# A change to a kernel

A Trainium2 kernel in raw Bass. Each change is traced through the code before it is run; then its result is given, and at the end why.

## The inputs

The reference program's inputs, by name, type and shape:

~~~text
x: float32 [4, 512, 512]
fside_BxS2xS2_0: float32 [4, 512, 512]
ctx_1024: float32 [4, 512, 256]
L0_attn_in_proj_weight: float32 [2048, 512]
L0_attn_conv1d_weight: float32 [1024, 1, 4]
L0_attn_x_proj_weight: float32 [160, 1024]
L0_attn_dt_proj_weight: float32 [1024, 128]
L0_attn_dt_proj_bias: float32 [1024]
L0_attn_A_log: float32 [1024, 16]
L0_attn_D: float32 [1024]
L0_attn_out_proj_weight: float32 [512, 1024]
L0_ffn_gate_w: float32 [16, 512]
L0_ffn_w1: float32 [16, 128, 512]
L0_ffn_w2: float32 [16, 512, 128]
L0_ffn_w3: float32 [16, 128, 512]
L0_ffn_ws_gate: float32 [512, 512]
L0_ffn_ws_up: float32 [512, 512]
L0_ffn_ws_down: float32 [512, 512]
L0_ffn_shared_gate_w: float32 [1, 512]
~~~

## The kernel

This version passes the check below. Parts that the changes do not touch are left out, as marked.

~~~python
from contextlib import ExitStack
import numpy as np
import concourse.bass as bass
from concourse import mybir
F32 = mybir.dt.float32
BF16 = mybir.dt.bfloat16
U32 = mybir.dt.uint32
ALU = mybir.AluOpType
ACT = mybir.ActivationFunctionType
AX = mybir.AxisListType
P = 128
B = 4
T = 512
D = 512
DI = 1024
NS = 16
DTR = 128
TAPS = 4
INT = 256
NE = 16
NSH = 4
TT = T // P
KD = D // P
NBLK = DI // P
UNITS = NBLK * NS
PAIRS = UNITS // 2
# ... lines 27 to 63 left out
TAIL = 8
LOGITS_AT = 2
ROUTE_AT = 5
ROUTE_EXP_AT = 6
ROUTE_PROB_AT = 8
RANK_AT = 14
# ... lines 70 to 85 stand in the diff
        def sb(name, shape, dt=F32):
            return ctx.enter_context(nc.sbuf_tensor(name, shape, dt))
        def sem(name):
            return ctx.enter_context(nc.semaphore(name))
        bc_dram = nc.dram_tensor("bc_dram", (2 * NS, T), F32, kind="Internal").ap()
        xs_dram = nc.dram_tensor("xs_dram", (ROUTED * P, D), F32, kind="Internal").ap()
# ... lines 92 to 102 left out
        dtb = sb("dtb", [P, NBLK])
# ... lines 104 to 110 left out
        x2 = sb("x2", [P, TT, D])
        x3T = sb("x3T", [P, KD, T])
        delta = sb("delta", [P, NBLK, T])
        u = sb("u", [P, NBLK, T])
        zg = sb("zg", [P, NBLK, T])
        BB = sb("BB", [P, NS, T])
        CB = sb("CB", [P, NS, T])
        du = sb("du", [P, 2, T])
# ... lines 119 to 121 left out
        xn = sb("xn", [P, TT, D])
        xT = sb("xT", [P, KD, T])
        hm = sb("hm", [P, 2, T])
        st = sb("st", [P, TT, 6])
        mv = sb("mv", [P, TT, 2])
        rstd = sb("rstd", [P, TT])
# ... lines 128 to 131 left out
        tw = sb("tw", [P, 2, TT])
# ... lines 133 to 140 left out
        guw = CB[:, 0:4, :]
        zb = BB[:, 4:8, :].rearrange("p a b -> p (a b)").bitcast(BF16)
        q_rows = [zb[:, 0:2048], zb[:, 2048:4096]]
        zb = CB[:, 4:8, :].rearrange("p a b -> p (a b)").bitcast(BF16)
        q_cols = [zb[:, 0:2048], zb[:, 2048:4096]]
        x1n = BB[:, 8:12, :]
        dnw = CB[:, 8:10, :].rearrange("p a (b i) -> p (a b) i", b=2)
        dnwT = CB[:, 10:12, :]
        hth = BB[:, 12:14, :].rearrange("p a (b i) -> p (a b) i", b=2)
# ... lines 150 to 155 stand in the diff
        xs = hm
        xsT = [xT[:, i, :].rearrange("p (k t) -> p k t", k=KD) for i in range(2)]
        ys = [xT[:, 2 + i, :] for i in range(2)]
        back = [[ew_up.rearrange("p s d -> p (s d)")[:, t * D:(t + 1) * D] for t in range(TT)],
# ... lines 160 to 174 left out
        sp_e = [pairs[:, i, :] for i in range(4)]
        sp_w = [late_pairs[:, i, :] for i in range(4)]
        sp_ln = [work[:, 4096 + i * T:4096 + (i + 1) * T] for i in range(4)]
        bank = [ctx.enter_context(nc.psum_tensor(f"bank{i}", [P, 512], F32)) for i in range(8)]
        acc = bank[0:4]
# ... lines 180 to 183 left out
        def rows_bank(r):
            return bank[1] if r < 2 else bank[0]
        def width(v):
            return TH if v < SHARED else P
        R = bank[4:7]
        Y = bank[7]
        S = {n: sem(n) for n in (
# ... lines 191 to 197 stand in the diff
            "x_res o_used xw_in var_ready rstd_ready xn_ready tr_done xc_ps s_arg s_pow diag_ready sbc_ps "
            "rinv_ready wdiag_ready mg_ready wsc_ps wsc_ready q_ready qT_ps qT_ready lin_ps h_ready hth_ready "
            "a_ready x3_ready lg_ps ex_arg ex_ready "
            "linkA linkAN linkLN linkX linkG linkO linkS").split()}
# ... lines 202 to 207 left out
        def wait(eng, name, value):
            if value > 0:
                eng.wait_ge(S[name], value)
        class Chain:
            def __init__(self, eng, name, base):
                self.eng, self.sem, self.base, self.n = eng, S[name], base, 0
            def mark(self, ins):
                self.n += 1
                ins.then_inc(self.sem, 1)
            def wait(self):
                self.eng.wait_ge(self.sem, self.base + self.n)
            def __call__(self, ins):
                self.mark(ins)
                self.wait()
# ... lines 222 to 225 left out
        def _(sp):
            def batch_x(b):
                return x[b].rearrange("(t p) d -> p t d", p=P)
            def load_x(b):
                if b >= 2:
                    sp.wait_ge(S["scattered"], 16 * 2 * TT * (b - 1))
                else:
                    wait(sp, "a_tr_done", TT * b)
                sp.dma_start(xn[:], batch_x(b)).then_inc(S["x_in"], 16)
            def weight(kind, b, i):
# ... lines 236 to 239 left out
                src = {"xi": w_in[i], "z": w_in[i + NBLK], "o": out_w[i]}[kind]
                sp.dma_start(wst[:, n % W_RING, :], src).then_inc(w_in_s[n % W_RING], 16)
# ... lines 242 to 244 left out
            def load_res(b):
                sp.wait_ge(S["dbu_ready"], PAIRS * b + PAIRS - 2)
                sp.dma_start(x1n, batch_x(b)).then_inc(S["x_res"], 16)
# ... lines 248 to 272 left out
            def load_up(be, w):
# ... lines 274 to 278 left out
                sp.dma_start(ew_up[:, n % UP_RING, :], expert(be, w)[:, 0:2 * D]).then_inc(up_in[n % UP_RING], 16)
            def load_down(be, w):
# ... lines 281 to 283 left out
                else:
                    wait(sp, "mix_done", 2 * TT * be)
                sp.dma_start(ew_dn[:, n % DOWN_RING, :], expert(be, w)[:, 2 * D:3 * D]
                             ).then_inc(down_in[n % DOWN_RING], 16)
            def load_rows(be, r):
# ... lines 289 to 291 left out
                elif be > 0:
                    sp.wait_ge(S["mix_done"], 2 * TT * be)
                sp.dma_start(xs[:, n % 2, :], xs_dram[r * P:(r + 1) * P, :]).then_inc(xs_in[n % 2], 16)
            def store_rows(be, r):
                n = ROUTED * be + r
                sp.wait_ge(S["y_ready"], n + 1)
                if r == 0:
                    wait(sp, "ys_back", 16 * 2 * TT * be)
                sp.dma_start(ys_dram[r * P:(r + 1) * P, :], ys[n % 2]).then_inc(ys_out[n % 2], 16)
            def load_first_experts(be):
                for w in range(UP_RING):
                    load_up(be, w)
                for w in range(DOWN_RING):
                    load_down(be, w)
            def load_experts(be):
# ... lines 307 to 312 left out
                sp.wait_ge(S["dl_ps"], NBLK * min(be + 2, B))
# ... lines 314 to 326 left out
            for dst, src in ((cw, conv_w), (dtb, dt_b), (dsk, d_skip), (A_sb, a_log), (xpw, xp_w),
                             (dtw, dt_w), (gatew, gate_w)):
                sp.dma_start(dst[:], src).then_inc(S["const_in"], 16)
# ... lines 330 to 336 stand in the diff
                bc_rows(b)
                wait(sp, "q_ready", 4 * TT * (b - 1) + 2 * TT)
                broadcast(b, 0)
                weights("z", b, 4, NBLK)
                wait(sp, "lin_ps", 2 * TT * b)
                broadcast(b, 1)
                weights("o", b, 0, 4)
                wait(sp, "linkO", 3 * TT * b)
# ... lines 345 to 350 stand in the diff
                    sp.wait_ge(S["zeros"], 1)
                    for r in range(ROUTED):
                        sp.dma_start(xs_dram[r * P:(r + 1) * P, :], x3T[:, 0, :]).then_inc(S["xs_zeroed"], 16)
                weights("o", b, 4, NBLK - 1)
                load_gate_up(b)
                if b + 1 < B:
# ... lines 357 to 364 left out
            sp.wait_ge(S["out_done"], 16 * B)
        @block.gpsimd
        def _(pool):
# ... lines 368 to 383 left out
            def power(ready, value, dst, src, exponent, done):
                pool.wait_ge(S[ready], value)
                nc.gpsimd.tensor_tensor(dst, src, exponent, ALU.pow).then_inc(S[done], 1)
            def head(a):
                power("a_var_ready", a + 1, rstd[:], mv[:, :, 1], halfpow[:, 1, :], "a_rstd_ready")
            def norm(l):
                power("var_ready", l + 1, rstd[:], mv[:, :, 1], halfpow[:, 1, :], "rstd_ready")
# ... lines 391 to 413 stand in the diff
                    pool.wait_ge(S["u_ready"], NBLK * b + j + 1)
                    wait(pool, "dbu_ready", PAIRS * b + NS // 2 * (j - 1))
                    nc.gpsimd.tensor_tensor(du[:, j % 2, :], delta[:, j, :], u[:, j, :], ALU.mult
                                            ).then_inc(S["du_ready"], 1)
                def chunk(k):
                    j, n0 = k // (NS // 2), 2 * (k % (NS // 2))
                    pool.wait_ge(S["du_ready"], NBLK * b + j + 1)
# ... lines 421 to 427 stand in the diff
                def pair(m):
                    lo, hi = prod[2 * (m % PAIR_SLOTS)], prod[2 * (m % PAIR_SLOTS) + 1]
                    pool.wait_ge(S["prod_done"], UNITS * b + 2 * m + 2)
                    nc.gpsimd.tensor_tensor(lo, lo, hi, ALU.add).then_inc(S["pair_ready"], 1)
                def scatter(i, t):
                    be = b - 1
                    if i == 0 and t == 0:
                        pool.wait_ge(S["route_done"], 2 * (be + 1))
                        pool.wait_ge(S["xn_ready"], TT * 2 * (be + 1))
# ... lines 437 to 441 left out
                    nc.gpsimd.indirect_dma_start(xs_dram[:, :], bass.IndirectOffsetOnAxis(ap=posi[:, i, t:t + 1], axis=0),
                                                 xn[:, t, :], None).then_inc(S["scattered"], 16)
                def gather(i, t):
# ... lines 445 to 451 left out
                    nc.gpsimd.indirect_dma_start(back[1 - i][t], None, ys_dram[:, :],
                                                 bass.IndirectOffsetOnAxis(ap=posi[:, i, t:t + 1], axis=0)
                                                 ).then_inc(S["ys_back"], 16)
                for k in range(PAIRS + TAIL):
                    if scan and k < PAIRS:
                        if k == 0:
                            du_block(0)
# ... lines 459 to 464 stand in the diff
                        for i in range(2):
                            for t in range(TT):
                                if k == SCATTER_AT + i:
                                    scatter(i, t)
                                if k == GATHER_AT + i:
# ... lines 470 to 479 left out
        def _(sc):
            def head(a, t):
                sc.wait_ge(S["a_tr_done"], TT * a + t + 1)
                if a > 1 and t == 0:
                    sc.wait_ge(S["gu_done"], VISITS * (a - 1))
                    for s in range(2):
                        sc.wait_ge(ys_out[s], 16 * ring_uses(a - 1, s))
                nc.scalar.copy(xT[:, :, t * P:(t + 1) * P],
                               bank[4 + t % 2][:, :].rearrange("p (k t) -> p k t", k=KD)).then_inc(S["xT_ready"], 1)
            def head_apply(a, t):
                sc.wait_ge(S["x_in"], 16 * (a + 1))
                sc.wait_ge(S["a_shift_ready"], a + 1)
                nc.scalar.activation(xn[:, t, :], xn[:, t, :], ACT.Identity, scale=rstd[:, t:t + 1],
                                     bias=shift[:, t:t + 1]).then_inc(S["a_xn_ready"], 1)
            def xi(a, m):
                ps = bank[6 + m % 2]
                sc.wait_ge(S["xi_ps"], NBLK * a + m + 1)
                if m < 2:
                    wait(sc, "down_done", VISITS * (a - 1))
                else:
                    sc.wait_ge(S["conv_done"], NBLK * a + m - 1)
                wait(sc, "y_done", NBLK * (a - 1) + m + 1)
# ... lines 502 to 504 left out
            def silu_x(a, m):
                sc.wait_ge(S["conv_done"], NBLK * a + m + 1)
                nc.scalar.activation(u[:, m, :], u[:, m, :], ACT.Silu).then_inc(S["u_ready"], 1)
            def z(a, m):
                sc.wait_ge(S["z_ps"], NBLK * a + m + 1)
                nc.scalar.activation(zg[:, m, :], bank[6 + m % 2][:, :], ACT.Silu).then_inc(S["z_ready"], 1)
            def bc_dt(a):
                sc.wait_ge(S["bc_ps"], a + 1)
                nc.scalar.copy(bcS, bank[4][0:2 * NS, :]).then_inc(S["bc_ready"], 1)
                sc.wait_ge(S["dt_ps"], a + 1)
                wait(sc, "mix_done", 2 * TT * (a - 1))
                nc.scalar.copy(dtT, bank[5][:, :]).then_inc(S["dt_ready"], 1)
            def softplus(a, group):
                ms = range(4 * group, 4 * group + 4)
# ... lines 519 to 535 stand in the diff
                             ew_up.rearrange("p s d -> p (s d)").rearrange("p (t d) -> p t d", t=TT)
                             ).then_inc(S["out_done"], 16)
            def scan_stage(b, scan, experts):
                def decay(c):
                    j, n, q = c // NS, c % NS, UNITS * b + c
                    if n == 0:
                        sc.wait_ge(S["delta_ready"], NBLK * b + j + 1)
                    wait(sc, "prod_done", q - RING + 1)
                    nc.scalar.activation(R[q % RING][:, :], delta[:, j, :], ACT.Exp, scale=A_sb[:, j, n:n + 1]
                                         ).then_inc(S["da_ready"], 1)
                def x3(i):
                    if i == 0:
                        sc.wait_ge(S["tr_done"], 2 * b)
                    nc.scalar.copy(x3T[:, i, :], acc[i][:, :]).then_inc(S["x3_ready"], 1)
                def router():
                    sc.wait_ge(S["ex_arg"], b)
                    nc.scalar.activation(pr[:, 0, :, :], pr[:, 0, :, :], ACT.Exp)
                    nc.scalar.activation(gm[:, 3, :], lg[:, :, NE], ACT.Exp, scale=-1.0).then_inc(S["ex_ready"], 1)
                def rows(r):
                    n = ROUTED * (b - 1) + r
                    sc.wait_ge(S["rows_ps"], n + 1)
                    if r >= 2:
                        sc.wait_ge(S["gu_done"], VISITS * (b - 1) + SHARED + r - 1)
                    nc.scalar.copy(xT[:, n % 2, :], rows_bank(r)[:, :]).then_inc(S["rows_ready"], 1)
                def tanh_g(v):
                    q, n = VISITS * (b - 1) + v, width(v)
                    sc.wait_ge(S["gu_done"], q + 1)
                    wait(sc, "t1_done", q - 1)
                    nc.scalar.activation(th[:, v % 2, 0:n], gu_bank(v)[:, 0:n], ACT.Tanh, scale=0.5
                                         ).then_inc(S["eth_ready"], 1)
                def y_rows(r):
                    n = ROUTED * (b - 1) + r
                    sc.wait_ge(S["down_done"], VISITS * (b - 1) + SHARED + r + 1)
                    if r >= 2:
                        sc.wait_ge(ys_out[n % 2], 16 * (ring_uses(b - 1, n % 2) + r // 2))
                    else:
                        sc.wait_ge(S["route_done"], 2 * b)
                    nc.scalar.copy(ys[n % 2], down_ps[1][:, :]).then_inc(S["y_ready"], 1)
                if scan:
                    sc.wait_ge(S["z_ready"], NBLK * (b + 1))
                    decay(0)
                    decay(1)
                for p in range(UNITS + TAIL):
# ... lines 579 to 593 left out
                                y_rows(r)
                    if scan and b + 1 < B:
# ... lines 596 to 601 stand in the diff
                for t in range(TT):
                    i = TT * side + t
                    nc.scalar.activation(src[:, t, :], src[:, t, :], ACT.Identity, scale=rr[:, 2, i:i + 1],
                                         bias=magic[:, 0:1]).then_inc(S["mg_ready"], 1)
            def weight_scales(m, layer):
                sc.wait_ge(S["wsc_ps"], 2 * m + layer + 1)
                nc.scalar.copy(wsc, acc[2][:, :]).then_inc(S["wsc_ready"], 1)
            def gates(m):
                for t in range(TT):
                    sc.wait_ge(S["h_ready"], TT * m + t + 1)
                    nc.scalar.activation(hth[:, t, :], x1n[:, t, 0:INT], ACT.Silu).then_inc(S["hth_ready"], 1)
            def phase1(a, m):
                if a is not None:
# ... lines 615 to 618 left out
                    if a == 0:
                        sc.wait_ge(S["const_in"], 16 * 7)
                        nc.scalar.activation(A_sb[:], A_sb[:], ACT.Exp).then_inc(S["a_exp"], 1)
# ... lines 622 to 625 left out
                    silu_x(a, 1)
                    for i in range(3, NBLK - 1):
                        xi(a, i)
# ... lines 629 to 634 stand in the diff
                if a is not None:
                    silu_x(a, NBLK - 2)
                    silu_x(a, NBLK - 1)
# ... lines 638 to 648 stand in the diff
                if a is not None:
                    softplus(a, 1)
                    for i in range(3, NBLK):
                        z(a, i)
# ... lines 653 to 660 stand in the diff
        @block.vector
        def _(ve):
# ... lines 663 to 665 left out
            def norm_stats(l, src, st, mv, var_ready, link):
                for t in range(TT):
                    link.mark(V.bn_stats(st[:, t, :], src[:, t, :]))
                link.wait()
                carrier()
                for t in range(TT):
                    link.mark(V.bn_aggr(mv[:, t, :], st[:, t, :]))
                link.wait()
                V.tensor_scalar(mv[:, :, 1], mv[:, :, 1], EPS_LN, None, ALU.add).then_inc(S[var_ready], 1)
                assert link.n == LINKS["LN"], ("LN", link.n)
            def norm_apply(l, src, dst, mv, rstd, var_ready, rstd_ready, xn_ready):
                ve.wait_ge(S[rstd_ready], l + 1)
                ve.wait_ge(S[var_ready], l + 1)
                for t in range(TT):
                    V.tensor_scalar(dst[:, t, :], src[:, t, :], mv[:, t, 0:1], rstd[:, t:t + 1],
                                    ALU.subtract, ALU.mult).then_inc(S[xn_ready], 1)
# ... lines 682 to 684 left out
            def head_shift(a):
                ve.wait_ge(S["a_rstd_ready"], a + 1)
                ve.wait_ge(S["a_var_ready"], a + 1)
                V.scalar_tensor_tensor(out=shift[:], in0=mv[:, :, 0], scalar=-1.0, in1=rstd[:],
                                       op0=ALU.mult, op1=ALU.mult).then_inc(S["a_shift_ready"], 1)
            linkA = [Chain(ve, "linkA", LINKS["A"] * a) for a in range(B)]
            def conv(a, m):
                link, xp = linkA[a], etm[:, m % 2, :]
                if m == 0:
                    link(V.memset(etm[:, :, 0:TAPS - 1], 0.0))
                ve.wait_ge(S["xpad_ready"], NBLK * a + m + 1)
                for j in range(TAPS - 1):
                    ins = V.scalar_tensor_tensor(out=u[:, m, :], in0=xp[:, j:j + T], scalar=cw[:, m, j:j + 1],
                                                 in1=u[:, m, :], op0=ALU.mult, op1=ALU.add)
# ... lines 699 to 726 stand in the diff
                    ve.wait_ge(S["da_ready"], q + 1)
                    ve.wait_ge(S["dbu_ready"], PAIRS * b + c // 2 + 1)
                    V.tensor_tensor_scan(R[q % RING][:, :], R[q % RING][:, :], dBu[:, c // 2 % CHUNK_SLOTS, c % 2, :],
                                         0.0, ALU.mult, ALU.add).then_inc(S["scan_done"], 1)
                def product(c):
                    n, q = c % NS, UNITS * b + c
# ... lines 733 to 738 stand in the diff
                    ve.wait_ge(S["nsum_done"], PAIRS * b + NS // 2 * (j + 1))
                    V.scalar_tensor_tensor(out=Y[:, :], in0=u[:, j, :], scalar=dsk[:, j:j + 1], in1=Y[:, :],
                                           op0=ALU.mult, op1=ALU.add).then_inc(S["linkS"], 1)
                    ve.wait_ge(S["linkS"], NBLK * b + j + 1)
                    V.tensor_tensor(zg[:, j, :], Y[:, :], zg[:, j, :], ALU.mult).then_inc(S["y_done"], 1)
                def expert_gate(v):
                    q, n = VISITS * (b - 1) + v, width(v)
                    ve.wait_ge(S["eth_ready"], q + 1)
                    wait(ve, "down_done", q - 1)
# ... lines 748 to 750 left out
                def expert_up(v):
                    q, n = VISITS * (b - 1) + v, width(v)
                    ve.wait_ge(S["t1_done"], q + 1)
                    V.tensor_tensor(eT[:, v % 2, 0:n], eT[:, v % 2, 0:n], gu_bank(v)[:, n:2 * n], ALU.mult
                                    ).then_inc(S["t2_done"], 1)
                def finish_shared(half):
                    ve.wait_ge(S["down_done"], VISITS * (b - 1) + NSH * (half + 1))
                    for i in range(TT // 2):
# ... lines 759 to 776 stand in the diff
                        scan_unit(p)
                    if scan and 1 <= p <= UNITS:
                        product(p - 1)
                    if scan and p >= NS + Y_BEHIND and p % NS == Y_BEHIND:
                        gated(p // NS - 1)
                    if experts:
# ... lines 783 to 794 left out
                                expert_up(v)
                        for half in range(2):
# ... lines 797 to 804 stand in the diff
                        if p == NORM_AT:
# ... lines 806 to 811 stand in the diff
                    self.x, self.w, self.wT = ((x1n, guw, guwT), (act, dnw, dnwT))[layer]
                    self.width = (D, INT)[layer]
                    self.kt = self.width // P
                    self.inv = (2, 7)[layer]
                def link(self, first):
                    done = COLUMN_LINKS + (sum(QUANT_LINKS[0]) if self.layer else 0) + sum(QUANT_LINKS[self.layer][:first])
                    return Chain(ve, "linkX", (COLUMN_LINKS + sum(map(sum, QUANT_LINKS))) * self.b + done)
                def reduce(self):
# ... lines 820 to 827 left out
                    link.wait()
# ... lines 829 to 832 left out
                def diag(self):
                    kt, link = self.kt, self.link(1)
                    ve.wait_ge(S["s_pow"], self.r + 1)
                    link(V.tensor_scalar(col[:, 5, 0:kt], col[:, 4, 0:kt], EPS_Q, None, ALU.max))
                    link(V.reciprocal(col[:, 6, 0:kt], col[:, 5, 0:kt]))
                    for d0, row in ((4, 6), (0, 5)):
                        for k in range(kt):
                            V.tensor_scalar(dg[:, d0 + k, :], ident[:], col[:, row, k:k + 1], None, ALU.mult
                                            ).then_inc(S["diag_ready"], 1)
                    assert link.n == QUANT_LINKS[self.layer][1], ("diag", link.n)
                def scales(self):
                    link = self.link(2)
# ... lines 845 to 853 stand in the diff
                        link.wait()
                        link(V.tensor_scalar(rr[:, 1, r0:r0 + TT], rr[:, 0, r0:r0 + TT], EPS_Q, 1.0 / QMAX,
                                             ALU.max, ALU.mult))
                        V.reciprocal(rr[:, 2, r0:r0 + TT], rr[:, 1, r0:r0 + TT]).then_inc(S["rinv_ready"], 1)
                    for t in range(TT):
                        V.tensor_scalar(dg[:, t, :], ident[:], rr[:, 1, TT + t:TT + t + 1], None, ALU.mult
                                        ).then_inc(S["wdiag_ready"], 1)
                    assert link.n == QUANT_LINKS[self.layer][2], ("scales", link.n)
                def integers(self):
                    for i in range(2 * TT):
                        ve.wait_ge(S["mg_ready"], 2 * TT * self.r + i + 1)
                        src, o = (self.x if i < TT else self.w)[:, i % TT, :], (i % TT) * self.width
                        V.tensor_scalar(q_rows[i // TT][:, o:o + self.width], src, MAGIC, QMAX,
                                        ALU.subtract, ALU.min).then_inc(S["q_ready"], 1)
# ... lines 868 to 874 left out
                def scaled(self, t, ready):
                    ve.wait_ge(S["lin_ps"], TT * self.r + t + 1)
                    V.scalar_tensor_tensor(out=x1n[:, t, :], in0=acc[t][:, :], scalar=rr[:, 1, t:t + 1], in1=wsc,
                                           op0=ALU.mult, op1=ALU.mult).then_inc(S[ready], 1)
# ... lines 879 to 887 stand in the diff
                for wT, row, kt in ((guwT, 1, KD), (dnwT, 8, 2)):
                    for k in range(kt):
                        link.mark(V.tensor_reduce(col[:, row, k:k + 1], wT[:, k, :], AX.X, ALU.max,
                                                  apply_absolute_value=True))
                link.wait()
                link.mark(V.tensor_scalar(col[:, 1, 0:KD], col[:, 1, 0:KD], EPS_Q, None, ALU.max))
# ... lines 894 to 897 left out
            def gated_rows(m):
                for t in range(TT):
                    ve.wait_ge(S["hth_ready"], TT * m + t + 1)
                    V.tensor_tensor(act[:, t, :], hth[:, t, :], x1n[:, t, INT:D], ALU.mult).then_inc(S["a_ready"], 1)
            def second_residual(m, q):
                link_o = 3 * TT * m
                for t in range(TT):
# ... lines 905 to 918 stand in the diff
                    residual(m)
                    ve.wait_ge(S["linkO"], 3 * TT * m + TT)
                    row_stats(m, 2 * m)
                if a is not None:
                    conv(a, 0)
                if m is not None:
# ... lines 925 to 935 stand in the diff
                if m is not None:
                    q0.diag()
                if a is not None:
# ... lines 939 to 944 stand in the diff
                    q0.integers()
                if a is not None:
                    conv(a, 7)
                if m is not None:
                    q0.transposed()
                    ve.wait_ge(S["wsc_ready"], q0.r + 1)
# ... lines 951 to 986 stand in the diff
                        softplus(a, i)
                    assert linkA[a].n == LINKS["A"], ("A", linkA[a].n)
# ... lines 989 to 996 left out
            def choice(b, link, step):
                link.wait()
# ... lines 999 to 1020 left out
                else:
# ... lines 1022 to 1027 left out
                    link.wait()
                    V.tensor_tensor(pr[:, 0, :, :], pr[:, 1, :, :], pr[:, 2, :, :], ALU.add
                                    ).then_inc(S["route_ready"], 1)
            def places(b, link, step):
                rank, count = ranks[:, 0, :, :], ranks[:, 1, :, :]
                link.wait()
# ... lines 1034 to 1081 left out
        def _(pe):
# ... lines 1083 to 1090 left out
            def head(a, t):
                pe.wait_ge(S["a_xn_ready"], TT * a + t + 1)
                if t < 2:
                    wait(pe, "prod_done", UNITS * a)
                else:
                    pe.wait_ge(S["xT_ready"], TT * a + t - 1)
                for k in range(KD):
                    ins = nc.tensor.transpose(bank[4 + t % 2][:, k * P:(k + 1) * P], xn[:, t, k * P:(k + 1) * P],
                                              ident[:])
                ins.then_inc(S["a_tr_done"], 1)
# ... lines 1101 to 1235 left out
            def diag_rows(m, layer):
                kt = (KD, 2)[layer]
                for side, (dst, d0) in enumerate(((acc[1], 4), (acc[0], 0))):
                    pe.wait_ge(S["diag_ready"], 2 * (KD + 2) * m + (2 * KD if layer else 0) + kt * (side + 1))
                    for i in range(kt):
                        ins = mm(dst[:, i * P:(i + 1) * P], ones[:], dg[:, d0 + i, :], start=True, stop=True)
                    ins.then_inc(S["sbc_ps"], 1)
            def scale_rows(m, layer):
                pe.wait_ge(S["wdiag_ready"], TT * (2 * m + layer + 1))
# ... lines 1245 to 1247 left out
            def integers(m, layer):
                r, kt = 2 * m + layer, (KD, 2)[layer]
                width = kt * P
# ... lines 1251 to 1275 left out
            def mixer_out(m, k):
                if k == 0:
                    wait(pe, "y_ready", ROUTED * m)
                    wait(pe, "rows_ready", ROUTED * m)
                    wait(pe, "t2_done", VISITS * m)
                pe.wait_ge(S["y_done"], NBLK * m + k + 1)
                slot = weights_in("o", m, k)
                for t in range(TT):
                    ins = mm(acc[t][:, :], zg[:, k, t * P:(t + 1) * P], wst[:, slot, :],
                             start=(k == 0), stop=(k == NBLK - 1))
# ... lines 1286 to 1297 stand in the diff
                        pe.wait_ge(S["const_in"], 16 * 7)
                    bc_dt(a, 0)
                if m is not None:
                    norm_transposes(2 * m, x1n, acc, "xn_ready", "tr_done")
# ... lines 1302 to 1404 left out
~~~

## The check

Each version is built for the chip and then run in the instruction-level simulator with its race detector on. The run must end, and the outputs must be finite and agree with the reference within bounds. A version can fail by a data race, a semaphore race, a deadlock, NaN or inf, wrong values, a read of memory that it has not written, or a refusal by the build. The simulator fills memory that was never written with NaN and refuses most reads of bytes that still belong to an earlier tile.

## Change 1, to the kernel above

~~~diff
--- before.py
+++ after.py
@@ -70,16 +70,16 @@
 RANK_VISIT = 3
 ROUTE_POS_AT = 16
 SCATTER_AT = 11
-GATHER_AT = 59
-COMBINE_AT = 130
+GATHER_AT = PAIRS + TAIL - 2
+COMBINE_AT = UNITS + TAIL - 2
 STATS_AT = 60
 NORM_AT = 66
 OUT_AT = 113
 def nsum_at(m):
     return 2 * m + (7 if m % (NS // 2) == 0 else 5)
-LINKS = {"A": 1 + 2 * NBLK + 2 * NBLK, "LN": 8, "G": 40}
+LINKS = {"A": 1 + 2 * NBLK, "LN": 8, "G": 40}
 COLUMN_LINKS = 10
-QUANT_LINKS = ((4 + 1, 2, 18), (2 + 1, 2, 18))
+QUANT_LINKS = ((4 + 1, 2, 14), (2 + 1, 2, 14))
 def build(nc, x, w_in, conv_w, xp_w, dt_w, dt_b, a_log, d_skip, out_w, gu_w, gu_wT, dn_w, dn_wT, gate_w,
           exp_w, out):
     with ExitStack() as ctx:
@@ -150,6 +150,7 @@
         act = BB[:, 14:16, :].rearrange("p a (b i) -> p (a b) i", b=2)
         dg = CB[:, 12:14, :].rearrange("p a (b c) -> p (a b) c", b=4)
         wsc = CB[:, 14, :]
+        wrow = CB[:, 15, :]
         etf = etm.rearrange("p s t -> p (s t)")
         th = etf[:, 0:T].rearrange("p (s t) -> p s t", s=2)
         eT = etf[:, T:2 * T].rearrange("p (s t) -> p s t", s=2)
@@ -191,7 +192,8 @@
             "const_in zero_done ident_done const_done a_exp init "
             "x_in a_var_ready a_rstd_ready a_xn_ready a_tr_done xT_ready "
             "xi_ps xpad_ready conv_done u_ready z_ps z_ready bc_ps bc_ready bc_out dt_ps dt_ready dl_ps "
-            "sp_abs sp_exp relu_ready sp_w_ready sp_ln_ready sp_err_ready delta_less delta_ready a_shift_ready "
+            "sp_abs sp_exp relu_ready sp_w_ready sp_ln_ready sp_inv_ready sp_lost sp_err_ready sum_ready delta_ready "
+            "a_shift_ready w_row w_scaled "
             "du_ready dbu_ready da_ready scan_done prod_done pair_ready nsum_done y_done "
             "rows_ps rows_ready gu_done eth_ready t1_done t2_done down_done shared_done y_ready "
             "mix_done out_done zeros xs_zeroed scattered ys_back route_ready rank_ps rank_copied route_done "
@@ -330,7 +332,6 @@
             for b in range(B):
                 if b > 0:
                     weights("xi", b, 3, NBLK)
-                    load_first_experts(b - 1)
                 else:
                     weights("xi", b, W_RING, NBLK)
                 weights("z", b, 0, 4)
@@ -345,6 +346,7 @@
                 broadcast(b, 2)
                 broadcast(b, 3)
                 if b > 0:
+                    load_first_experts(b - 1)
                     load_experts(b - 1)
                 else:
                     load_x(1)
@@ -391,23 +393,38 @@
             def smooth(m, layer):
                 kt = (KD, 2)[layer]
                 power("s_arg", 2 * m + layer + 1, col[:, 4, 0:kt], col[:, 3, 0:kt], halfpow[:, 0, 0:kt], "s_pow")
-            def softplus(a, m):
+            def softplus_sum(a, m):
+                pool.wait_ge(S["sp_ln_ready"], NBLK * a + m + 1)
+                nc.gpsimd.tensor_tensor(delta[:, m, :], delta[:, m, :], sp_ln[m % 4], ALU.add
+                                        ).then_inc(S["sum_ready"], 1)
+            def softplus_less(a, m):
+                pool.wait_ge(S["sum_ready"], NBLK * a + m + 1)
                 pool.wait_ge(S["sp_err_ready"], NBLK * a + m + 1)
-                nc.gpsimd.tensor_tensor(delta[:, m, :], delta[:, m, :], sp_e[m % 4], ALU.subtract
-                                        ).then_inc(S["delta_less"], 1)
+                nc.gpsimd.tensor_tensor(delta[:, m, :], delta[:, m, :], sp_w[m % 4], ALU.subtract
+                                        ).then_inc(S["delta_ready"], 1)
+            def scale_weights(m, layer):
+                src, n = ((guw, D), (dnw, INT))[layer]
+                pool.wait_ge(S["w_row"], 2 * m + layer + 1)
+                for t in range(TT):
+                    nc.gpsimd.tensor_tensor(src[:, t, :], src[:, t, :], wrow[:, 0:n], ALU.mult
+                                            ).then_inc(S["w_scaled"], 1)
             def phase1(a, m):
                 if m is not None:
                     norm(2 * m)
                     smooth(m, 0)
+                    scale_weights(m, 0)
                     smooth(m, 1)
-                if a is not None:
-                    for i in range(NBLK // 2):
-                        softplus(a, i)
+                    scale_weights(m, 1)
+                if a is not None:
+                    for i in range(4):
+                        softplus_sum(a, i)
+                    for i in range(4):
+                        softplus_less(a, i)
                 if m is not None:
                     norm(2 * m + 1)
                 if a is not None:
-                    for i in range(NBLK // 2, NBLK):
-                        softplus(a, i)
+                    for i in range(4, 8):
+                        softplus_sum(a, i)
             def scan_stage(b, scan, experts):
                 def du_block(j):
                     pool.wait_ge(S["delta_ready"], NBLK * b + j + 1)
@@ -421,7 +438,7 @@
                     pool.wait_ge(bcast[n0 // 4], 32 * (b + 1))
                     wait(pool, "scan_done", UNITS * b + 2 * (k - CHUNK_SLOTS + 1))
                     if k == 2:
-                        pool.wait_ge(S["delta_ready"], NBLK * (b + 1))
+                        pool.wait_ge(S["sum_ready"], NBLK * (b + 1))
                     nc.gpsimd.tensor_tensor(
                         dBu[:, k % CHUNK_SLOTS, :, :], du[:, j % 2:j % 2 + 1, :].broadcast_to([P, 2, T]),
                         BB[:, n0:n0 + 2, :], ALU.mult).then_inc(S["dbu_ready"], 1)
@@ -459,6 +476,9 @@
                         if k % (NS // 2) == 5 and k // (NS // 2) + 1 < NBLK:
                             du_block(k // (NS // 2) + 1)
                         chunk(k)
+                        if k == 1:
+                            for i in range(4, 8):
+                                softplus_less(b, i)
                     if scan and 0 <= k - PAIR_BEHIND < PAIRS:
                         pair(k - PAIR_BEHIND)
                     if experts:
@@ -519,17 +539,24 @@
                 for m in ms:
                     sc.wait_ge(S["dl_ps"], NBLK * a + m + 1)
                     if m >= 4:
-                        sc.wait_ge(S["delta_less"], NBLK * a + m - 3)
+                        sc.wait_ge(S["sp_err_ready"], NBLK * a + m - 3)
                     nc.scalar.activation(sp_e[m % 4], bank[4 + m % 2][:, :], ACT.Abs, bias=dtb[:, m:m + 1]
                                          ).then_inc(S["sp_abs"], 1)
+                    nc.scalar.activation(delta[:, m, :], bank[4 + m % 2][:, :], ACT.Relu, bias=dtb[:, m:m + 1]
+                                         ).then_inc(S["relu_ready"], 1)
                 for m in ms:
                     sc.wait_ge(S["sp_abs"], NBLK * a + m + 1)
                     nc.scalar.activation(sp_e[m % 4], sp_e[m % 4], ACT.Exp, scale=-1.0).then_inc(S["sp_exp"], 1)
                 for m in ms:
                     sc.wait_ge(S["sp_w_ready"], NBLK * a + m + 1)
                     if m >= 4:
-                        sc.wait_ge(S["delta_ready"], NBLK * a + m - 3)
+                        sc.wait_ge(S["sum_ready"], NBLK * a + m - 3)
                     nc.scalar.activation(sp_ln[m % 4], sp_w[m % 4], ACT.Ln).then_inc(S["sp_ln_ready"], 1)
+                for m in ms:
+                    sc.wait_ge(S["sp_ln_ready"], NBLK * a + m + 1)
+                    sc.wait_ge(S["sp_lost"], NBLK * a + m + 1)
+                    nc.scalar.activation(sp_w[m % 4], sp_ln[m % 4], ACT.Exp, scale=-1.0
+                                         ).then_inc(S["sp_inv_ready"], 1)
             def store(be):
                 sc.wait_ge(S["mix_done"], 2 * TT * (be + 1))
                 sc.dma_start(out[be].rearrange("(t p) d -> p t d", p=P),
@@ -596,6 +623,10 @@
                         for t in range(TT):
                             if p == NORM_AT + 2 + 2 * t:
                                 head_apply(b + 1, t)
+            def weight_row(m, layer):
+                n = (D, INT)[layer]
+                sc.wait_ge(S["sbc_ps"], 2 * (2 * m + layer) + 2)
+                nc.scalar.copy(wrow[:, 0:n], acc[0][:, 0:n]).then_inc(S["w_row"], 1)
             def magic_rows(m, layer, side):
                 src = ((x1n, guw), (act, dnw))[layer][side]
                 sc.wait_ge(S["rinv_ready"], 2 * (2 * m + layer) + side + 1)
@@ -629,6 +660,7 @@
                         silu_x(a, i - 1)
                     xi(a, NBLK - 1)
                 if m is not None:
+                    weight_row(m, 0)
                     magic_rows(m, 0, 0)
                     magic_rows(m, 0, 1)
                     weight_scales(m, 0)
@@ -638,11 +670,14 @@
                     bc_dt(a)
                 if m is not None:
                     gates(m)
+                    if m > 0:
+                        store(m - 1)
                 if a is not None:
                     softplus(a, 0)
                     for i in range(3):
                         z(a, i)
                 if m is not None:
+                    weight_row(m, 1)
                     magic_rows(m, 1, 0)
                     magic_rows(m, 1, 1)
                     weight_scales(m, 1)
@@ -653,8 +688,6 @@
             for b in range(B):
                 phase1(b, b - 1 if b > 0 else None)
                 scan_stage(b, True, b > 0)
-                if b > 0:
-                    store(b - 1)
             phase1(None, B - 1)
             scan_stage(B, False, True)
             store(B - 1)
@@ -699,28 +732,21 @@
                     if j < TAPS - 2:
                         link(ins)
                 ins.then_inc(S["conv_done"], 1)
-            def relu(a, m):
-                ve.wait_ge(S["sp_abs"], NBLK * a + m + 1)
-                V.tensor_scalar(delta[:, m, :], bank[4 + m % 2][:, :], dtb[:, m:m + 1], 0.0, ALU.add, ALU.max
-                                ).then_inc(S["relu_ready"], 1)
             def one_more(a, m):
                 ve.wait_ge(S["sp_exp"], NBLK * a + m + 1)
                 if m >= 4:
-                    ve.wait_ge(S["sp_ln_ready"], NBLK * a + m - 3)
+                    ve.wait_ge(S["delta_ready"], NBLK * a + m - 3)
                 V.tensor_scalar(sp_w[m % 4], sp_e[m % 4], 1.0, None, ALU.add).then_inc(S["sp_w_ready"], 1)
             def lost(a, m):
-                link, i = linkA[a], m % 4
+                i = m % 4
                 ve.wait_ge(S["sp_w_ready"], NBLK * a + m + 1)
-                link(V.scalar_tensor_tensor(out=sp_e[i], in0=sp_w[i], scalar=1.0, in1=sp_e[i],
-                                            op0=ALU.subtract, op1=ALU.subtract))
-                if m > 0:
-                    ve.wait_ge(S["sp_err_ready"], NBLK * a + m)
-                link(V.reciprocal(du[:, 1, :], sp_w[i]))
-                V.tensor_tensor(sp_e[i], sp_e[i], du[:, 1, :], ALU.mult).then_inc(S["sp_err_ready"], 1)
+                V.scalar_tensor_tensor(out=sp_e[i], in0=sp_w[i], scalar=1.0, in1=sp_e[i],
+                                       op0=ALU.subtract, op1=ALU.subtract).then_inc(S["sp_lost"], 1)
             def softplus(a, m):
-                ve.wait_ge(S["sp_ln_ready"], NBLK * a + m + 1)
-                ve.wait_ge(S["delta_less"], NBLK * a + m + 1)
-                V.tensor_tensor(delta[:, m, :], delta[:, m, :], sp_ln[m % 4], ALU.add).then_inc(S["delta_ready"], 1)
+                i = m % 4
+                ve.wait_ge(S["sp_lost"], NBLK * a + m + 1)
+                ve.wait_ge(S["sp_inv_ready"], NBLK * a + m + 1)
+                V.tensor_tensor(sp_w[i], sp_e[i], sp_w[i], ALU.mult).then_inc(S["sp_err_ready"], 1)
             def scan_stage(b, scan, experts):
                 def scan_unit(c):
                     q = UNITS * b + c
@@ -733,6 +759,8 @@
                     ve.wait_ge(S["scan_done"], q + 1)
                     ve.wait_ge(bcast[n // 4], 32 * (b + 1))
                     wait(ve, "nsum_done", PAIRS * b + c // 2 - PAIR_SLOTS + 1)
+                    if 4 <= c < 8:
+                        ve.wait_ge(S["delta_ready"], NBLK * b + c + 1)
                     V.tensor_tensor(prod[c % (2 * PAIR_SLOTS)], R[q % RING][:, :], CB[:, n, :], ALU.mult
                                     ).then_inc(S["prod_done"], 1)
                 def gated(j):
@@ -759,18 +787,6 @@
                         t = half * TT // 2 + i
                         V.scalar_tensor_tensor(out=x2[:, t, :], in0=down_ps[i][:, :], scalar=sg[:, t:t + 1],
                                                in1=x2[:, t, :], op0=ALU.mult, op1=ALU.add).then_inc(S["shared_done"], 1)
-                def combine(i):
-                    be = b - 1
-                    if i == 0:
-                        ve.wait_ge(S["ys_back"], 16 * 2 * TT * (be + 1))
-                    for t in range(TT):
-                        if i == 0:
-                            ve.wait_ge(S["shared_done"], TT * be + t + 1)
-                        else:
-                            ve.wait_ge(S["mix_done"], 2 * TT * be + t + 1)
-                        V.scalar_tensor_tensor(out=back[1 - i][t], in0=back[1 - i][t], scalar=tw[:, i, t:t + 1],
-                                               in1=x2[:, t, :] if i == 0 else back[1][t],
-                                               op0=ALU.mult, op1=ALU.add).then_inc(S["mix_done"], 1)
                 link = Chain(ve, "linkG", LINKS["G"] * (b - 1)) if experts else None
                 for p in range(UNITS + TAIL):
                     if scan and p < UNITS:
@@ -797,8 +813,8 @@
                             if VISIT_AT[NSH * (half + 1) - 1] + FINISH_BEHIND == p:
                                 finish_shared(half)
                         for i in range(2):
-                            if p == COMBINE_AT + i:
-                                combine(i)
+                            if not scan and p == COMBINE_AT + i:
+                                combine(b - 1, i)
                     if scan and b + 1 < B:
                         if p == STATS_AT:
                             head_stats(b + 1)
@@ -806,6 +822,17 @@
                             head_shift(b + 1)
                 if experts:
                     assert link.n == LINKS["G"], ("G", link.n)
+            def combine(be, i):
+                if i == 0:
+                    ve.wait_ge(S["ys_back"], 16 * 2 * TT * (be + 1))
+                for t in range(TT):
+                    if i == 0:
+                        ve.wait_ge(S["shared_done"], TT * be + t + 1)
+                    else:
+                        ve.wait_ge(S["mix_done"], 2 * TT * be + t + 1)
+                    V.scalar_tensor_tensor(out=back[1 - i][t], in0=back[1 - i][t], scalar=tw[:, i, t:t + 1],
+                                           in1=x2[:, t, :] if i == 0 else back[1][t],
+                                           op0=ALU.mult, op1=ALU.add).then_inc(S["mix_done"], 1)
             class Quant:
                 def __init__(self, b, layer):
                     self.b, self.layer, self.r = b, layer, 2 * b + layer
@@ -845,9 +872,12 @@
                     for side, (src, row) in enumerate(((self.x, acc[1]), (self.w, acc[0]))):
                         r0 = TT * side
                         ve.wait_ge(S["sbc_ps"], 2 * self.r + side + 1)
-                        for t in range(TT):
-                            link.mark(V.tensor_tensor(src[:, t, :], src[:, t, :], row[:, 0:self.width], ALU.mult))
-                        link.wait()
+                        if side == 0:
+                            for t in range(TT):
+                                link.mark(V.tensor_tensor(src[:, t, :], src[:, t, :], row[:, 0:self.width], ALU.mult))
+                            link.wait()
+                        else:
+                            ve.wait_ge(S["w_scaled"], TT * (self.r + 1))
                         for t in range(TT):
                             link.mark(V.tensor_reduce(rr[:, 0, r0 + t:r0 + t + 1], src[:, t, :], AX.X, ALU.max,
                                                       apply_absolute_value=True))
@@ -879,9 +909,9 @@
             def residual(b):
                 ve.wait_ge(S["o_used"], NBLK * (b + 1))
                 ve.wait_ge(S["x_res"], 16 * (b + 1))
-                wait(ve, "mix_done", 2 * TT * b)
+                ve.wait_ge(S["a_tr_done"], TT * min(b + 2, B))
                 for t in range(TT):
-                    V.tensor_tensor(x2[:, t, :], x1n[:, t, :], acc[t][:, :], ALU.add).then_inc(S["linkO"], 1)
+                    V.tensor_tensor(xn[:, t, :], x1n[:, t, :], acc[t][:, :], ALU.add).then_inc(S["linkO"], 1)
             def weight_columns(m):
                 link = Chain(ve, "linkX", (COLUMN_LINKS + sum(map(sum, QUANT_LINKS))) * m)
                 ve.wait_ge(S["xw_in"], 64 * (m + 1))
@@ -905,14 +935,12 @@
                     q.scaled(t, "linkO")
                 for t in range(TT):
                     ve.wait_ge(S["linkO"], link_o + TT + t + 1)
-                    V.tensor_tensor(x2[:, t, :], x2[:, t, :], x1n[:, t, :], ALU.add).then_inc(S["linkO"], 1)
+                    V.tensor_tensor(x2[:, t, :], xn[:, t, :], x1n[:, t, :], ALU.add).then_inc(S["linkO"], 1)
                 ve.wait_ge(S["linkO"], link_o + 3 * TT)
             def row_stats(m, l):
-                norm_stats(l, x2, st, mv, "var_ready", Chain(ve, "linkLN", LINKS["LN"] * l))
+                norm_stats(l, x2 if l % 2 else xn, st, mv, "var_ready", Chain(ve, "linkLN", LINKS["LN"] * l))
             def rows_norm(m, l):
-                if l % 2 == 1:
-                    ve.wait_ge(S["a_tr_done"], TT * min(l // 2 + 2, B))
-                norm_apply(l, x2, xn if l % 2 else x1n, mv, rstd, "var_ready", "rstd_ready", "xn_ready")
+                norm_apply(l, x2 if l % 2 else xn, xn if l % 2 else x1n, mv, rstd, "var_ready", "rstd_ready", "xn_ready")
             def phase1(a, m):
                 if m is not None:
                     q0, q1 = Quant(m, 0), Quant(m, 1)
@@ -925,11 +953,11 @@
                     rows_norm(m, 2 * m)
                 if a is not None:
                     conv(a, 1)
-                    conv(a, 2)
                 if m is not None:
                     weight_columns(m)
                     q0.reduce()
                 if a is not None:
+                    conv(a, 2)
                     conv(a, 3)
                 if a is not None:
                     conv(a, 4)
@@ -939,6 +967,9 @@
                     conv(a, 5)
                 if m is not None:
                     q0.scales()
+                    if m > 0:
+                        combine(m - 1, 0)
+                        combine(m - 1, 1)
                 if a is not None:
                     conv(a, 6)
                 if m is not None:
@@ -951,36 +982,34 @@
                     for t in range(TT):
                         q0.scaled(t, "h_ready")
                     gated_rows(m)
-                if a is not None:
-                    for i in range(4):
-                        relu(a, i)
                 if m is not None:
                     q1.reduce()
-                    q1.diag()
-                    q1.scales()
                 if a is not None:
                     for i in range(4):
                         one_more(a, i)
+                if m is not None:
+                    q1.diag()
+                if a is not None:
                     for i in range(4):
                         lost(a, i)
                 if m is not None:
+                    q1.scales()
                     q1.integers()
                 if a is not None:
                     for i in range(4):
                         softplus(a, i)
                 if m is not None:
                     q1.transposed()
-                if a is not None:
-                    for i in range(4, 8):
-                        relu(a, i)
                 if m is not None:
                     ve.wait_ge(S["wsc_ready"], q1.r + 1)
                     second_residual(m, q1)
                     row_stats(m, 2 * m + 1)
-                    rows_norm(m, 2 * m + 1)
                 if a is not None:
                     for i in range(4, 8):
                         one_more(a, i)
+                if m is not None:
+                    rows_norm(m, 2 * m + 1)
+                if a is not None:
                     for i in range(4, 8):
                         lost(a, i)
                     for i in range(4, 8):
@@ -1286,12 +1315,14 @@
                 ins.then_inc(S["o_used"], 1)
             def phase1(a, m):
                 if a is not None:
-                    for t in range(TT):
-                        head(a, t)
+                    head(a, 0)
+                    head(a, 1)
+                if m is not None:
+                    mixer_out(m, NBLK - 1)
+                if a is not None:
+                    head(a, 2)
+                    head(a, 3)
                     xi(a, 0)
-                if m is not None:
-                    mixer_out(m, NBLK - 1)
-                if a is not None:
                     xi(a, 1)
                     xi(a, 2)
                     if m is None:
~~~

### Trace

1. Hunks in order.
   - GATHER_AT becomes 70 and COMBINE_AT 134. LINKS["A"] becomes 17. The third QUANT_LINKS entry becomes 14.
   - `wrow = CB[:, 15, :]` is new. Semaphores gain `sp_inv_ready sp_lost sum_ready w_row w_scaled` and lose `delta_less`.
   - SP: `load_first_experts` moves after `broadcast(b, 3)`.
   - Pool: softplus splits into sum and less; `scale_weights` is new; less 4..7 runs at k == 1 of the scan; chunk 2 waits `sum_ready`.
   - ScalarE: relu, an Exp of -ln, `weight_row`, and `store` moved into phase1.
   - VectorE: relu and reciprocal leave; products 4..7 gain a wait; combine moves to phase1 except in the last stage; residual targets `xn`; several blocks are reordered.
   - PE: heads 2 and 3 follow the last `mixer_out`.

2. Link counts. In `conv`, m == 0 gives one link, and j = 0, 1 give two each for 8 blocks: 17, matching `1 + 2 * NBLK`. In `scales`, side 0 marks 4 products and 4 reduces and links 1, making 9; side 1 makes 5. The total of 14 matches.

3. Is `wrow` written and reused safely? `sbc_ps` rises by 2 per layer; the wait `2 * (2 * m + layer) + 2` means that both diag products are done. ScalarE then reads acc[0] while VectorE reads acc[1], which are different banks. Pool reads `wrow` from SBUF only, as the Trainium skill's PSUM page requires. For m=0, layer 0, `w_row` is 1, Pool adds 4 to `w_scaled`, and VectorE waits for 4; layer 1 uses 2 and 8; m=3, layer 1 uses 8 and 32. The second copy into `wrow` follows `magic_rows(m, 0, 1)`, whose `rinv_ready` follows VectorE's wait on `w_scaled`. The weights have landed, because the chain to `w_row` passes `weight_columns` with `xw_in` 64*(m+1). `broadcast(b, 3)` follows `linkO` 3*TT*b, after both scalings. `dnw[:, t, :]` is [128, 256], equal to `wrow[:, 0:256]`. Closed.

4. Can the first `weight_row` block VectorE? It sits after `xi(a, 7)`, which waits `conv_done` NBLK*a+6, so convs 0..5. VectorE issues conv 5 before `q0.scales`, and the last silu in that loop, block 5, needs the same count. Moving conv 2 past `q0.reduce` delays silu 2, but the printed PE prefix reaches `norm_transposes` after `bc_dt(a, 0)` only. No cycle in these lines.

5. Can the second one block? ScalarE runs softplus group 0, z 0..2, then `weight_row(m, 1)`. Group 0 needs `sp_w_ready` and `sp_lost`; VectorE issues `one_more`, `q1.diag`, `lost` before `q1.scales`. `q1.diag` needs `s_pow`, which Pool gives before `scale_weights(m, 1)`. z 0..2 need PE's `z_ps`. Whether PE issues those z products ahead of `scale_rows(m, 1)`, which now waits transitively on `weight_row`, lies in left-out lines. This stays open as a residual risk.

6. Softplus buffers, a=0. Abs of m=4 waits `sp_err_ready` 1, after VectorE's last read of `sp_e[0]`. `one_more(4)` waits `delta_ready` 1, after Pool's read of `sp_w[0]`. Ln of m=4 waits `sum_ready` 1; ScalarE's own Exp read of `sp_ln[0]` is covered by the `sp_err_ready` 1 wait, since VectorE raises that after its wait on `sp_inv_ready` 1. Exp overwrites `sp_w` only after `sp_lost`. Does the sum read delta before relu? Relu precedes Ln on ScalarE, and the Trainium skill's PSUM page states strict FIFO for that queue, so `sp_ln_ready` covers it. The result is relu + ln(w) - lost/w, the same formula, with exp(-ln w) as the reciprocal inside a tiny correction.

7. Does Pool's order hang? Pool finishes sums and lesses 0..3 before `norm(2m+1)`. Their `sp_err_ready` comes from VectorE's softplus 0..3, ahead of `second_residual` and `row_stats`. VectorE then runs `one_more` 4..7 and only afterwards `rows_norm`, which needs Pool's norm. Sums 4..7 follow that norm. No cycle.

8. Scan start. Chunk 0 needs `delta_ready` NBLK*b+1, already given. After chunk 1, Pool runs lesses 4..7, giving `delta_ready` 5..8 for b=0. Product 4 waits for 5 and product 7 for 8; scan unit 5 ahead of product 4 needs chunk 2 anyway. Does chunk 2 overwrite `sp_ln` while ScalarE's Exp reads it? Chunk 2 follows the lesses, whose `sp_err_ready` follows `sp_inv_ready`. The waits that guard `late_pairs` fit slots 4..7; the slot mapping is left out.

9. Residual into `xn`. For m=0, `a_tr_done` must reach 8, so all heads of a=1 have read `xn`. PE heads 2 and 3 need `xT_ready` from heads 0 and 1 only, so placing `mixer_out` between them makes no cycle. For m=3 the wait is min(5,4)*4 = 16, already reached before stage 3; is the scatter of be=2, which reads `xn`, finished? VectorE's routed `expert_gate` waits `eth_ready`, downstream of `gu_done` and the row loads from `xs_dram`; the `scattered` wait in `load_experts` is left out, but those rows depend on the scatter. `second_residual` reads `xn` before `rows_norm` 2m+1 rewrites it.

10. Combine. Stage b with scan skips it; `phase1(·, m)` runs be=m-1 for m=1,2,3, and stage B runs be=3: every batch once, `mix_done` 8 per batch. x2 is read by combine before `second_residual` overwrites it; `tw` changes only in a later stage. Gathers at k=70, 71 lie below PAIRS+TAIL=72; combines at p=134, 135 below 136.

11. What went with the old `store`? Its `mix_done` wait ordered ScalarE behind combine. In phase1, `bc_dt` keeps `wait(sc, "mix_done", 2 * TT * (a - 1))`, met by `combine(a - 2)`. The earlier `bcS` copy follows `silu_x(a, 7)`, which needs conv 7, after combine on VectorE. `store(m - 1)` follows `gates`, also after combine. SP reloads `ew_up` after `linkO`; any `out_done` wait inside `load_up` is left out, and the count it could use, 16*(b-1), is reachable by then.

12. Forecast. No printed line yields a race, stale value or wrong count. The riskiest new access is ScalarE's rewrite of `sp_w` and its later reuse by products 4..7, closed by `ve.wait_ge(S["delta_ready"], NBLK * b + c + 1)`. The one open threat is a hang through PE's hidden order of z and `scale_rows`. A pass is the more likely result.

Verdict before the run: it passes the check (chance of passing: 69 in 100).

### Result

The version passed the check.

## Why change 1 passed

A near version deadlocked:

~~~text
DeadlockException: Deadlock detected!
simulate(): machine quiescent with 62 timeline(s) still parked — deadlock:
  core 0 I-1149: parked on SemWait { wait: SyncWait { sync_type: semaphore, id: 119, ant_name: Some("bc_ready"), wait_mode: sem_ge_imm, wait_value: Some(3), wait_reg: None }, receive_overhead_ns: 0 }
  core 0 I-11742: parked on SemWait { wait: SyncWait { sync_type: semaphore, id: 136, ant_name: Some("w_scaled"), wait_mode: sem_ge_imm, wait_value: Some(12), wait_reg: None }, receive_overhead_ns: 7 }
[cut]
~~~

From that version to this one:

~~~diff
--- before.py
+++ after.py
@@ -660,6 +660,4 @@
                         silu_x(a, i - 1)
                     xi(a, NBLK - 1)
-                if m is not None and m > 0:
-                    store(m - 1)
                 if m is not None:
                     weight_row(m, 0)
@@ -673,4 +671,6 @@
                 if m is not None:
                     gates(m)
+                    if m > 0:
+                        store(m - 1)
                 if a is not None:
                     softplus(a, 0)
~~~

The place most easily broken is where ScalarE waits for `mix_done`. `combine(m - 1, ...)` raises it on VectorE, but only after `q0.scales()`, whose weight side waits `ve.wait_ge(S["w_scaled"], TT * (self.r + 1))`. Pool's `scale_weights` raises that after `w_row`, which ScalarE's `weight_row(m, 0)` raises.

The near version put `store(m - 1)` ahead of `weight_row(m, 0)`. For m=1, `store(0)` waits `mix_done` 8; VectorE stands before `combine(0, ...)` at `w_scaled` 4*(2+1) = 12, the value in the message; Pool's third `w_row` can come only from ScalarE, behind its own wait. The ring is ScalarE, VectorE, Pool, ScalarE. The other printed park, `bc_ready` 3, fits a=2, whose `bc_dt` comes later on ScalarE: likely a consequence. The printed lines do not show ScalarE's wait.

Here `store(m - 1)` follows `gates(m)`. By then `weight_row(m, 0)` is issued, and `gates` needs `h_ready`, which VectorE raises after both combines, so the wait is met.

The deciding rule comes from the code, with the Trainium skill's PSUM page calling the ScalarE queue strict FIFO: a wait holds everything behind it on that engine, so no wait may stand ahead of the instruction it depends on.

On a chip. No chip run of this version is shown, and a pass in the simulator leaves that open.

The trace in hindsight. The forecast was right. Step 11 decided it, with "`store(m - 1)` follows `gates`, also after combine"; step 4 asked whether `weight_row` can block, but neither joined the two into the ring through `w_row` and `w_scaled`.

Step 9 is false in "need `xT_ready` from heads 0 and 1 only": `head` also waits `a_xn_ready` at TT*a+t+1. The recounted totals 17, 14, 70, 134 and 32 hold.

Step 12 called the `sp_w` reuse the riskiest; the slot mapping it needs is left out, so that was a guess. Step 5's hidden PE order and step 11's `out_done` wait rested on left-out lines; the pass settles that neither hangs in the simulator.

To carry over. When a store with a completion wait moves within an engine's stream, check that nothing queued behind it on that engine feeds, through the other engines, the counter it waits for.
